# A change to a kernel

A Trainium2 kernel in raw Bass. Each change is traced through the code before it is run; then its result is given, and at the end why.

## The inputs

The reference program's inputs, by name, type and shape:

~~~text
x: float32 [3125, 256]
src: int32 [100000]
dst: int32 [100000]
edge_attr_64: float32 [100000, 64]
edge_weight: float32 [100000]
L0_gnn_W1: float32 [256, 256]
L0_gnn_att_src1: float32 [4, 64]
L0_gnn_att_dst1: float32 [4, 64]
L0_gnn_b1: float32 [256]
L0_gnn_W2: float32 [256, 256]
L0_gnn_att_src2: float32 [4, 64]
L0_gnn_att_dst2: float32 [4, 64]
L0_gnn_b2: float32 [256]
L1_gnn_Wq: float32 [256, 256]
L1_gnn_bq: float32 [256]
L1_gnn_Wk: float32 [256, 256]
L1_gnn_bk: float32 [256]
L1_gnn_Wv: float32 [256, 256]
L1_gnn_bv: float32 [256]
L2_gnn_W: float32 [320, 256]
L2_gnn_b: float32 [256]
L2_gnn_gamma: float32 [256]
L2_gnn_beta: float32 [256]
L3_gnn_W: float32 [4, 256, 64]
L3_gnn_a_self: float32 [4, 64]
L3_gnn_a_neigh: float32 [4, 64]
L3_gnn_bias: float32 [4, 64]
~~~

## The kernel

This version passes the check below. Parts that the changes do not touch are left out, as marked.

~~~python
from contextlib import ExitStack
import concourse.bass as bass
from concourse import mybir
P = 128
ALU = mybir.AluOpType
ACT = mybir.ActivationFunctionType
F32 = mybir.dt.float32
BF16 = mybir.dt.bfloat16
I32 = mybir.dt.int32
U32 = mybir.dt.uint32
AX = mybir.AxisListType
ENG = mybir.EngineType
N, D, E, DE = 3125, 256, 100000, 64
# ... lines 14 to 16 left out
STEP = 16
HALF = 8
QUAD = 4
# ... lines 20 to 25 left out
TURNS = U // STEP
TAIL = -(-(-(-E // P) + NB - 1 - (TURNS - 1) * STEP) // QUAD)
PADNODE = NP - 1
ACCW = D + 8
TABW = D + 4
MASKW = 3 * P + 1
BUFS = 3
# ... lines 33 to 40 left out
        self.sem, self.n = sem, 0
    def up(self, instruction, by=1):
# ... lines 43 to 47 left out
def gnn_kernel(nc, x_in, src_in, dst_in, attr_in, ew_in, W1, as1, ad1, b1, W2, as2, ad2, b2, Wq, bq, Wk, bk, Wv, bv,
               L2W, L2b, L2g, L2be, L3W, L3as, L3an, L3b, out, upto=99, dumps=None):
    ctx = ExitStack()
    def sb(name, shape, dt=F32, c=ctx):
        return c.enter_context(nc.sbuf_tensor(name, shape, dt))
# ... lines 53 to 61 left out
        def sem(self, name):
            s = nc.alloc_semaphore(f"{name}_{taken[0]}")
            self.sems.append(s)
            return s
# ... lines 66 to 113 left out
    def sort_by_source():
        BLOCKS = T // HALF
        with ExitStack() as c:
# ... lines 117 to 307 left out
            M = ["rank0", "compare1", "rank1", "compare0"]
# ... lines 309 to 313 left out
            WB = P + 2 * NB
            HB = HALF // 2
# ... lines 316 to 497 left out
        def __init__(self, name, ph, c, count, turns=1):
# ... lines 499 to 520 left out
    def units(o, tables=False, scatter=0, pad=0):
        od = order[o]
        with ExitStack() as c:
# ... lines 524 to 570 left out
            with nc.Block() as block:
                @block.vector
                def _(eng):
# ... lines 574 to 576 left out
                    def tile_units(l):
                        own(eng.tensor_tensor_scan(uvs(l)[0], ones_row(l), cnt[0:rows_of(l), :], 0.0, ALU.mult, ALU.add))
                        own(eng.tensor_tensor(uvs(l)[0], uvs(l)[0], cnt[0:rows_of(l), :], ALU.subtract))
                        first = ends[:, 0, :] if l == "d" else group_ends[:, 0, :]
# ... lines 581 to 584 left out
                    def lists_of_units(l):
                        k = lists.index(l)
                        to = order[l]
# ... lines 588 to 680 left out
                def _(eng):
# ... lines 682 to 688 left out
                    for j in range(UC):
                        eng.indirect_dma_start(out=rec[:, j, :, :].rearrange("p e f -> p (e f)"), out_offset=None,
                                               in_=od["recs"].rearrange("(t e) f -> t (e f)", e=P),
                                               in_offset=bass.IndirectOffsetOnAxis(ap=tuu[:, j:j + 1], axis=0))\
# ... lines 693 to 767 left out
    def renew(tag, kind, mats, w_ap, vecs=(), guard=0.0, b_aps=(), scores=None, gathered=None, stores=(), columns=None,
              addend=None, counted=None, scatter=0, pad=0):
        M = len(mats)
        H = 8 if kind == "dot_add" else 4
        F = D // H
# ... lines 773 to 775 left out
        CW = F + 2 if gat else F + 1
        width = D + 8 if scores else D
        SETS = 3 if M == 1 else 2
        with ExitStack() as c:
            W = sb(f"rn_w_{tag}", [P, 2, M * width], F32, c)
            B = sb(f"rn_b_{tag}", [P, max(1, len(b_aps)), D], F32, c)
            V = sb(f"rn_v_{tag}", [P, 2, D], F32, c)
            prod = sb(f"rn_prod_{tag}", [P, 2, 2, D], F32, c)
            R = sb(f"rn_r_{tag}", [P, max(1, len(vecs)), D], F32, c)
# ... lines 785 to 819 left out
            with nc.Block() as block:
                @block.vector
                def _(eng):
                    st = Steps(vec)
                    def did(name, b, ins):
                        st.up(ins)
                        mark[name, b] = st.n
# ... lines 827 to 863 left out
                        did("both", b, eng.tensor_tensor(agg(b), agg(b), by_head(node_a[:, b, 0:D]), ALU.add))
# ... lines 865 to 904 left out
                    def ahead(b):
                        did("ahead", b, eng.tensor_tensor(x_sb[:, b, :], x_sb[:, b, :], beta, ALU.add))
                    def out_of(b, m):
                        if m == 0:
                            eng.wait_ge(done, b + 1)
                        if counted == m:
                            to = per_head(mats[m][:, b, 0:D + 8], 8, D // 8)
                            ins = eng.tensor_tensor(to, pM[:, slot(b, m), 0:D].rearrange("p (h f) -> p h f", h=8),
                                                    B[:, m, :].rearrange("p (h f) -> p h f", h=8), ALU.add)
                        else:
                            ins = eng.tensor_tensor(mats[m][:, b, 0:D], pM[:, slot(b, m), 0:D], B[:, m, :], ALU.add)
# ... lines 916 to 952 left out
                    for i in range(-6, NB + 2):
# ... lines 954 to 962 left out
                        first, second = [], []
# ... lines 964 to 1087 left out
                def _(eng):
                    eng.wait_ge(wl, 16 * n_w)
                    def turn(b):
                        eng.wait_ge(vec, mark["scaled", b])
                        if b >= 2:
                            eng.wait_ge(relued, 2 * (b - 1))
                        for k in range(2):
                            tr = eng.transpose(pT[:, b % 2, k * P:(k + 1) * P], hn[:, b % 3, k * P:(k + 1) * P], ident[:, :])
                        tr.then_inc(turned, 1)
                    def project(b):
# ... lines 1098 to 1103 left out
                        for m in range(M):
                            for k in range(2):
                                mm = eng.matmul(pM[:, slot(b, m), 0:width], hT[:, b % 2, k, :],
# ... lines 1107 to 1116 left out
    def leave(tag, vec_, guard):
        H, F = 4, DE
        PIECE = 5
        full = N // P
        with ExitStack() as c:
            B = sb(f"lv_b_{tag}", [P, D], F32, c)
# ... lines 1123 to 1160 left out
    class Turn:
# ... lines 1162 to 1164 left out
        def plus(self, d):
            return Turn(self.i, self.k + d, self.bufs)
# ... lines 1167 to 1171 left out
        def at(self, name, turn):
            return (turn.n + self.lead) * len(self.names) + self.place[name]
# ... lines 1174 to 1178 left out
        def did(self, name, instruction):
            assert self.names[self.k] == name, (self.names[self.k], name)
            instruction.then_inc(self.sem, 1 + self.behind)
            self.k, self.behind = (self.k + 1) % len(self.names), 0
# ... lines 1183 to 1185 left out
    def attend(tag, o, table, kind, scatter=0):
        od = order[o]
        H, F = 4, D // 4
        own_max = kind == "self"
        KX = 2 if own_max else 1
        C = 4 * KX
        CW = F + KX
        W = H * CW
        R = H * STEP
# ... lines 1195 to 1207 left out
        M = ["scores", "mm0", "mm1", "mm2", "mm3", "trip1", "mm4", "mm5", "mm6", "mm7", "trip2", "mm8", "mm9", "mm10", "mm11",
             "trip3", "spread0", "trip4", "mm12", "mm13", "mm14", "mm15", "back_turned", "spread1", "joined"]
        with ExitStack() as c:
            ring = sb(f"at_ring_{tag}", [P, BUFS * STEP, TABW], F32, c)
            idx = sb(f"at_idx_{tag}", [P, BUFS, STEP], U32, c)
# ... lines 1213 to 1223 left out
            fwd = sb(f"at_fwd_{tag}", [R, P], F32, c)
            full = sb(f"at_full_{tag}", [R, P], F32, c)
            bwd = sb(f"at_bwd_{tag}", [R, P], F32, c)
# ... lines 1227 to 1229 left out
            line_f = sb(f"at_linef_{tag}", [1, H, STEP], F32, c)
            line_b = sb(f"at_lineb_{tag}", [1, H, STEP], F32, c)
            run_f = sb(f"at_runf_{tag}", [1, H, STEP], F32, c)
            run_b = sb(f"at_runb_{tag}", [1, H, STEP], F32, c)
            less = sb(f"at_less_{tag}", [R, EX + 1], F32, c)
            expd = sb(f"at_exp_{tag}", [R, EX + 1], F32, c)
            al = sb(f"at_al_{tag}", [P, KX, H, STEP], F32, c)
            hot = sb(f"at_hot_{tag}", [P, 2, QUAD, P], F32, c)
            rows = sb(f"at_rows_{tag}", [P, 2, QUAD, H, CW], F32, c)
# ... lines 1239 to 1253 left out
            vec, act, mat, fed, told, cleared = (ph.sem(n) for n in (
                "at_vector", "at_scalar", "at_tensor", "at_fed", "at_told", "at_cleared"))
            landed = [[ph.sem(f"at_landed{s}_{q}") for q in range(4)] for s in range(BUFS)]
            idx_in = [ph.sem(f"at_idx_in{s}") for s in range(BUFS)]
# ... lines 1258 to 1271 left out
            with nc.Block() as block:
                @block.sync
                def _(eng):
                    units_of = lambda t: bass.ds(t.n * STEP, STEP)
                    def feed_idx(t):
                        eng.dma_start(idx[:, t.slot, :], od["oth"][:, units_of(t)]).then_inc(idx_in[t.slot], 16)
# ... lines 1278 to 1289 left out
                    def feed_rows(t, h):
                        eng.dma_start(rows_r[:, h, :], od["relrow"][bass.ds(t.n * STEP + h * HALF, HALF), :]
                                      .rearrange("(o t) e -> o (t e)", o=1).to_broadcast([P, HALF * P])).then_inc(rows_in[h], 16)
# ... lines 1293 to 1302 left out
                    def step(t, first):
                        if not first:
                            eng.wait_ge(vec, v.at("shrink", t.plus(-1)))
                        feed_masks(t.plus(2))
                        if not first:
                            eng.wait_ge(act, s.at("hot3", t.plus(-1)))
                        feed_nrel(t.plus(1))
                        eng.wait_ge(mat, m.at("scores", t))
# ... lines 1311 to 1322 left out
                    eng.wait_ge(idx_in[0], 16 * (LAPS + 1))
# ... lines 1324 to 1326 left out
                def _(eng):
                    def gather(t, quads):
                        eng.wait_ge(idx_in[t.slot], t.lap * 16 + 16)
                        for q in range(quads):
                            eng.wait_ge(mat, m.at(f"mm{q * QUAD + QUAD - 1}", t.plus(-2)))
                            eng.sem_inc(fed, 1)
                            for u in range(q * QUAD, (q + 1) * QUAD):
                                eng.indirect_dma_start(
                                    out=ring[:, t.slot * STEP + u, :], out_offset=None, in_=table,
                                    in_offset=bass.IndirectOffsetOnAxis(ap=idx[:, t.slot, u:u + 1], axis=0))\
                                    .then_inc(landed[t.slot][q], 16)
# ... lines 1338 to 1345 left out
                def _(eng):
# ... lines 1347 to 1349 left out
                    eng.memset(line_f[:, :, 0:1], -BIG).then_inc(vec, 1)
                    eng.memset(line_b[:, :, STEP - 1:STEP], -BIG).then_inc(vec, 1)
                    eng.sem_inc(vec, 2 * len(V) - 4)
# ... lines 1353 to 1355 left out
                    def step(t, sums, scores, spreads, short=False):
                        a = t.plus(-1)
                        quads = TAIL if short and not scores else STEP // QUAD
# ... lines 1359 to 1368 left out
                        def add(*us):
                            for u in us:
# ... lines 1371 to 1373 left out
                                eng.wait_ge(mat, m.at(f"mm{u}", t))
                                done("rescale" if u < 2 else f"add{u - 2}", t)
                                to = acc2[:, u % 2, bass.ds(gs[u], 1), 0:W]
                                v.did(f"add{u}", eng.tensor_tensor(to, to, po[:, u % 4:u % 4 + 1, 0:W], ALU.add))
                        def weigh_rows(q):
                            if not sums or q >= quads:
                                return v.skip(f"rows{q}")
                            us = slice(q * QUAD, (q + 1) * QUAD)
                            v.did(f"rows{q}", eng.tensor_tensor(
                                rows[:, q % 2, :, :, 0:F],
                                ring[:, a.slot * STEP + q * QUAD:a.slot * STEP + (q + 1) * QUAD, 0:D]
                                .rearrange("p u (h f) -> p u h f", h=H),
                                pe[:, 0:R].rearrange("p (h u) -> p h u", h=H)[:, :, us].rearrange("p h u -> p u h")
                                .rearrange("p u (h o) -> p u h o", o=1).to_broadcast([P, QUAD, H, F]), ALU.mult))
                        if sums:
                            done("factor", a)
                            to = acc2[:, :, bass.ds(gs[0], 1), 0:W].rearrange("p a o (h f) -> p (a o) h f", h=H)
                            v.did("rescale", eng.tensor_tensor(to, to, factor.rearrange("p (a h o) -> p a h o", a=1, o=1).to_broadcast([P, 2, H, CW]),
                                                               ALU.mult))
                            eng.wait_ge(act, s.at("alphas", a))
# ... lines 1394 to 1397 left out
                        if scores:
                            eng.wait_ge(mat, m.at("scores", t))
# ... lines 1400 to 1405 left out
                            eng.wait_ge(masks_in[t.slot], t.lap * (16 * (H + 3)) + 16 * (H + 3))
# ... lines 1407 to 1414 left out
                            v.did("fwd", eng.tensor_tensor_scan(fwd[:, :], brk, tops_in, -BIG, ALU.add, ALU.max))
# ... lines 1416 to 1419 left out
                        if scores:
                            eng.wait_ge(mat, m.at("trip1", t))
# ... lines 1422 to 1433 left out
                        if scores:
                            eng.wait_ge(mat, m.at("trip2", t))
# ... lines 1436 to 1439 left out
                            v.did("bwd", eng.tensor_tensor_scan(bwd[:, ::-1], brk_after, full[:, ::-1], -BIG,
                                                                ALU.add, ALU.max))
# ... lines 1442 to 1445 left out
                        if scores:
                            eng.wait_ge(mat, m.at("trip3", t))
# ... lines 1448 to 1454 left out
                        if scores:
                            eng.wait_ge(mat, m.at("trip4", t))
# ... lines 1457 to 1473 left out
                        if scores:
                            eng.wait_ge(act, s.at("alphas", t))
# ... lines 1476 to 1486 left out
                def _(eng):
                    def step(t, sums, scores, spreads, short=False):
                        a = t.plus(-1)
                        quads = TAIL if short and not scores else STEP // QUAD
                        def reduce(q):
                            for j in range(QUAD):
# ... lines 1493 to 1496 left out
                                if j == 0:
                                    eng.wait_ge(vec, v.at(f"rows{q}", t))
# ... lines 1499 to 1503 left out
                        def trip(k, after, out, of, size):
# ... lines 1505 to 1507 left out
                            eng.sem_inc(told, 1)
                            m.did(f"trip{k}", eng.transpose(out, of, ident[0:size, 0:size]))
                        def spread(h, gs):
# ... lines 1511 to 1515 left out
                            for k in range(HALF):
                                u = h * HALF + k
                                mm = eng.matmul(pb[:, u, :, :].rearrange("p k c -> p (k c)"),
# ... lines 1519 to 1522 left out
                        if scores:
# ... lines 1524 to 1526 left out
                            eng.sem_inc(told, 1)
# ... lines 1528 to 1547 left out
                        if scores:
                            eng.wait_ge(act, s.at("exp", t))
                            eng.sem_inc(told, 1)
# ... lines 1551 to 1558 left out
                        if spreads:
# ... lines 1560 to 1562 left out
                            for k in range(3):
                                mm = eng.matmul(joined[0:C * STEP, :], parts[:, k, :, :].rearrange("p c u -> p (c u)"),
# ... lines 1565 to 1568 left out
                    eng.sem_inc(mat, 2 * len(M))
                    run(eng, step)
                @block.scalar
                def _(eng):
                    done = lambda name, t: eng.wait_ge(act, s.at(name, t))
                    def step(t, sums, scores, spreads, short=False):
                        a = t.plus(-1)
                        quads = TAIL if short and not scores else STEP // QUAD
                        def one_hot(q, of, free):
                            if q >= quads:
                                return s.skip(f"away{q}", f"hot{q}")
                            if free is not None:
                                eng.wait_ge(mat, free)
                            for j in range(QUAD):
                                k = q * QUAD + j
                                ins = eng.activation(hot[:, q % 2, j, :], iota_row[:, :], ACT.Abs,
# ... lines 1585 to 1589 left out
                        def extras(q, free):
                            if q >= quads:
                                return s.skip(f"ext{q}")
                            eng.wait_ge(mat, free)
                            s.did(f"ext{q}", eng.activation(
                                rows[:, q % 2, :, :, F:CW],
                                al[:, :, :, q * QUAD:(q + 1) * QUAD].rearrange("p k h u -> p u h k"), ACT.Copy))
                        def hot_rows(h):
# ... lines 1598 to 1600 left out
                            if scores:
                                eng.wait_ge(mat, m.at(f"spread{h}", a))
# ... lines 1603 to 1606 left out
                        if sums:
                            done("alphas", a)
# ... lines 1609 to 1622 left out
                        if scores:
                            eng.wait_ge(vec, v.at("shrink", t))
                            s.did("exp", eng.activation(expd[:, :], less[:, :], ACT.Exp))
                            eng.wait_ge(mat, m.at("back_turned", t))
                            s.did("alphas", eng.activation(al[:, :, :, :].rearrange("p k h u -> p (k h u)"), pe[:, 0:KX * R],
                                                           ACT.Copy))
                            eng.wait_ge(nrel_in[t.slot], t.lap * 16 + 16)
                            one_hot(0, t, m.at("mm11", t) if sums else None)
                        else:
                            s.skip("exp", "alphas", "away0", "hot0")
                        if spreads:
                            eng.wait_ge(mat, m.at("spread1", t))
                            s.did("parts", eng.activation(parts[:, :, :, :],
                                                          pb[:, :, :, :].rearrange("p u k c -> p k c u"), ACT.Copy))
                            n = t.plus(1)
                            for q in range(TAIL if short else STEP // QUAD):
                                eng.wait_ge(landed[n.slot][q], n.lap * 64 + 64)
                            if scores:
                                eng.wait_ge(mat, m.at("scores", t))
                            s.did("picked", eng.activation(
                                picked[:, :, :], ring[:, n.slot * STEP:(n.slot + 1) * STEP, D:TABW]
                                .rearrange("p u h -> p h u"), ACT.Copy))
                            eng.wait_ge(mat, m.at("joined", t))
# ... lines 1646 to 1652 left out
    def attend_dot(tag, o, table, k_tab, scatter):
        od = order[o]
        H, F = 8, D // 8
        CW = F + 1
        W = H * CW
        R = H * STEP
        BUF = 2
        PAIRS = STEP // 2
        EVEN = TURNS // BUF - 1
        V = ["prod0", "prod1", "rows0", "dot0", "rows1", "factor", "rescale", "prod2", "prod3", "dot1", "add0", "add1", "add2", "add3",
             "prod4", "prod5", "dot2", "prod6", "prod7", "dot3", "add4", "fwd", "add5", "add6", "add7",
             "col1", "carried", "carry", "add8", "add9", "full", "bwd", "add10", "add11", "col2", "back",
             "add12", "add13", "top", "under", "shrink", "add14", "add15"]
        B = ["rows2", "rows3"]
        A = ["away1", "hot1", "away2", "hot2", "far_r0", "hot_r0", "away3", "hot3", "far_r1", "hot_r1", "exp", "alphas",
             "away0", "hot0"]
        M = ["keys2", "keys3", "mm0", "mm1", "mm2", "mm3", "keys4", "keys5", "mm4", "mm5", "keys6", "keys7", "mm6", "mm7",
             "scores", "trip1", "mm8", "mm9", "trip2", "mm10", "mm11", "trip3", "mm12", "mm13",
             "trip4", "mm14", "mm15", "next0", "next1", "back_turned"]
        with ExitStack() as c:
            ring = sb(f"ad_ring_{tag}", [P, BUF * STEP, D + W], F32, c)
            idx = sb(f"ad_idx_{tag}", [P, BUF, STEP], U32, c)
            nrel = sb(f"ad_nrel_{tag}", [P, BUF, STEP], F32, c)
            masks = sb(f"ad_masks_{tag}", [R, BUF, P + 1], F32, c)
            totf = sb(f"ad_totf_{tag}", [1, BUF, H, STEP], F32, c)
            totb = sb(f"ad_totb_{tag}", [1, BUF, H, STEP], F32, c)
            tot_last = sb(f"ad_totl_{tag}", [1, BUF], F32, c)
            rows_r = sb(f"ad_rr_{tag}", [P, 2, HALF * P], BF16, c)
            hot_r = sb(f"ad_hr_{tag}", [P, 2, HALF * P], F32, c)
            prod = sb(f"ad_prod_{tag}", [P, QUAD, D], F32, c)
            dots = sb(f"ad_dots_{tag}", [P, H, STEP], F32, c)
            fwd = sb(f"ad_fwd_{tag}", [R, P], F32, c)
# ... lines 1685 to 1689 stand in the diff
            run_f = sb(f"ad_runf_{tag}", [1, H, STEP], F32, c)
            run_b = sb(f"ad_runb_{tag}", [1, H, STEP], F32, c)
            less = sb(f"ad_less_{tag}", [R, P + 1], F32, c)
            expd = sb(f"ad_exp_{tag}", [R, P + 1], F32, c)
            al = sb(f"ad_al_{tag}", [P, H, HALF], F32, c)
            hot = sb(f"ad_hot_{tag}", [P, 2, QUAD, P], F32, c)
            po = ps(f"ad_po_{tag}", [P, 4, 512], c)
            pk = ps(f"ad_pk_{tag}", [P, 2, 512], c)
            tt = ps(f"ad_tt_{tag}", [P, 512], c)
            pe = ps(f"ad_pe_{tag}", [P, 512], c)
            spare = pe[:, 2 * P:4 * P]
            factor = pe[:, R + H:R + 2 * H]
            logits = tt[:, 0:P]
            row1, row3 = tt[0:1, P:P + R], tt[0:1, 2 * P:2 * P + R]
            col2, col4 = tt[0:R, 2 * P + R:2 * P + R + 1], tt[0:R, 2 * P + R + 1:2 * P + R + 2]
            row1_h, row3_h = (r.rearrange("o (h u) -> o h u", h=H) for r in (row1, row3))
            line = lambda ap: ap.rearrange("o h u -> o (h u)")
            ph = Phase()
            vec, act, mat, wtd, fed, told = (
                ph.sem(n) for n in ("ad_vector", "ad_scalar", "ad_tensor", "ad_weighted", "ad_fed", "ad_told"))
            landed = [[ph.sem(f"ad_landed{b}_{q}") for q in range(4)] for b in range(BUF)]
            idx_in = [ph.sem(f"ad_idx_in{b}") for b in range(BUF)]
            nrel_in = [ph.sem(f"ad_nrel_in{b}") for b in range(BUF)]
# ... lines 1713 to 1718 stand in the diff
            def run(step):
                step(turn(0, 0), False, True, True)
                with step.eng.Fori(0, EVEN) as i:
                    for k in range(1, BUF + 1):
                        step(turn(i, k), True, True, True)
                step(last(1), True, True, True)
                step(last(2), True, True, False, True)
                step(last(3), True, False, False, True)
            with nc.Block() as block:
                @block.sync
                def _(eng):
                    units_of = lambda t: bass.ds(t.n * STEP, STEP)
                    def feed_idx(t):
                        eng.dma_start(idx[:, t.slot, :], od["oth"][:, units_of(t)]).then_inc(idx_in[t.slot], 16)
                    def feed_nrel(t):
                        eng.dma_start(nrel[:, t.slot, :], od["nrel"][:, units_of(t)]).then_inc(nrel_in[t.slot], 16)
                    def feed_masks(t):
                        for h in range(H):
                            eng.dma_start(masks[h * STEP:(h + 1) * STEP, t.slot, :], od["masks"][units_of(t), P:2 * P + 1])\
                                .then_inc(masks_in[t.slot], 16)
                        for w, to in ((0, totf[:, t.slot, :, 1:STEP]), (1, totb[:, t.slot, :, 0:STEP - 1])):
                            eng.dma_start(to, od["totals"][w:w + 1, bass.ds(t.n * STEP + w, STEP - 1)]
                                          .rearrange("w (o u) -> w o u", o=1).to_broadcast([1, H, STEP - 1]))\
# ... lines 1742 to 1744 left out
                    def feed_rows(t, h):
                        eng.dma_start(rows_r[:, h, :], od["relrow"][bass.ds(t.n * STEP + h * HALF, HALF), :]
                                      .rearrange("(o t) e -> o (t e)", o=1).to_broadcast([P, HALF * P])).then_inc(rows_in[h], 16)
                    for k in range(BUF):
# ... lines 1749 to 1756 left out
                    def step(t, first, more):
                        if not first:
                            eng.wait_ge(vec, v.at("shrink", t.plus(-1)))
                        feed_masks(t.plus(1))
                        if more:
                            eng.wait_ge(vec, v.at("dot3", t))
                            feed_idx(t.plus(2))
                            eng.wait_ge(act, s.at("hot_r0", t))
                            feed_rows(t.plus(2), 0)
                        if not first:
                            eng.wait_ge(act, s.at("hot3", t))
                        feed_nrel(t.plus(1))
                        if more:
                            eng.wait_ge(act, s.at("hot_r1", t))
                            feed_rows(t.plus(2), 1)
                    moving.feed(eng, 0, 0)
                    step(turn(0, 0), True, True)
                    with eng.Fori(0, EVEN) as i:
                        for k in range(1, BUF + 1):
                            step(turn(i, k), False, True)
                    step(last(1), False, False)
# ... lines 1778 to 1818 stand in the diff
                    done = lambda name, t: eng.wait_ge(vec, v.at(name, t))
                    eng.memset(totf[:, :, :, 0:1], -BIG).then_inc(vec, 1)
                    eng.memset(totb[:, :, :, STEP - 1:STEP], -BIG).then_inc(vec, 1)
                    eng.memset(line_f[:, :, 0:1], -BIG).then_inc(vec, 1)
                    eng.memset(line_b[:, :, STEP - 1:STEP], -BIG).then_inc(vec, 1)
                    eng.memset(acc2[:, 0, :, :], 0.0).then_inc(vec, 1)
                    eng.memset(acc2[:, 1, :, :], 0.0).then_inc(vec, len(V) - 5)
                    def step(t, sums, scores, spreads, short=False):
                        a = t.plus(-1)
                        scored = TAIL if short else STEP // QUAD
                        quads = TAIL if short and not scores else STEP // QUAD
                        brk = masks[:, t.slot, 0:P]
                        brk_after = masks[:, t.slot, P:0:-1]
                        gs = []
                        def groups(first, count):
                            if sums:
                                gs.extend(nc.values_load_multi_w_load_instructions(
                                    od["gof"][0:1, bass.ds(a.n * STEP + first, count)], engines=[ENG.DVE], min_val=0, max_val=NB,
                                    skip_runtime_bounds_check_because="the table is clamped to NB on the chip")[1])
                        def add(*us):
                            for u in us:
                                if not sums or u >= quads * QUAD:
                                    v.skip(f"add{u}")
                                    continue
                                eng.wait_ge(mat, m.at(f"mm{u}", t))
                                done("rescale" if u < 2 else f"add{u - 2}", t)
                                to = acc2[:, u % 2, bass.ds(gs[u], 1), 0:W]
                                v.did(f"add{u}", eng.tensor_tensor(to, to, po[:, u % 4:u % 4 + 1, 0:W], ALU.add))
                        def weigh_rows(q):
                            if not sums:
                                return v.skip(f"rows{q}")
                            us = slice(q * QUAD, (q + 1) * QUAD)
                            to = ring[:, a.slot * STEP + q * QUAD:a.slot * STEP + (q + 1) * QUAD, D:D + W]\
                                .rearrange("p u (h f) -> p u h f", h=H)
                            v.did(f"rows{q}", eng.tensor_tensor(
                                to, to, pe[:, 0:R].rearrange("p (h u) -> p h u", h=H)[:, :, us].rearrange("p h u -> p u h")
                                .rearrange("p u (h o) -> p u h o", o=1).to_broadcast([P, QUAD, H, CW]), ALU.mult))
                        def products(p):
# ... lines 1857 to 1859 left out
                            if p % 2 == 0:
                                eng.wait_ge(landed[t.slot][q], t.lap * 64 + 64)
                                if q or sums:
                                    done(f"dot{q - 1}" if q else "dot3", t if q else a)
                            eng.wait_ge(mat, m.at(f"keys{p}", t) if p >= 2 else m.at(f"next{p}", a))
                            v.did(f"prod{p}", eng.tensor_tensor(
                                prod[:, (p % 2) * 2:(p % 2) * 2 + 2, :], ring[:, u:u + 2, 0:D],
                                pk[:, p % 2, :].rearrange("p (u d) -> p u d", u=2), ALU.mult))
# ... lines 1868 to 1876 left out
                        if sums:
                            eng.wait_ge(mat, m.at("back_turned", a))
                            eng.wait_ge(act, s.at("alphas", a))
                        weigh_rows(0)
                        groups(0, HALF)
                        dot(0)
                        weigh_rows(1)
                        groups(HALF, HALF)
                        if sums:
# ... lines 1886 to 1889 left out
                            to = acc2[:, :, bass.ds(gs[0], 1), 0:W].rearrange("p a o (h f) -> p (a o) h f", h=H)
                            v.did("rescale", eng.tensor_tensor(to, to, factor.rearrange("p (a h o) -> p a h o", a=1, o=1).to_broadcast([P, 2, H, CW]),
                                                               ALU.mult))
# ... lines 1893 to 1905 left out
                        if scores:
                            eng.wait_ge(mat, m.at("scores", t))
                            eng.wait_ge(masks_in[t.slot], t.lap * (16 * (H + 3)) + 16 * (H + 3))
                            v.did("fwd", eng.tensor_tensor_scan(fwd[:, :], brk, logits, -BIG, ALU.add, ALU.max))
# ... lines 1910 to 1912 left out
                        if scores:
                            eng.wait_ge(mat, m.at("trip1", t))
# ... lines 1915 to 1925 left out
                        if scores:
                            eng.wait_ge(mat, m.at("trip2", t))
                            v.did("full", eng.tensor_tensor_scan(full[:, :], brk, logits, col2, ALU.add, ALU.max))
                            done("full", t)
                            v.did("bwd", eng.tensor_tensor_scan(bwd[:, ::-1], brk_after, full[:, ::-1], -BIG,
                                                                ALU.add, ALU.max))
# ... lines 1932 to 1934 left out
                        if scores:
                            eng.wait_ge(mat, m.at("trip3", t))
# ... lines 1937 to 1944 left out
                        if scores:
                            eng.wait_ge(mat, m.at("trip4", t))
# ... lines 1947 to 1963 left out
                def _(eng):
                    def step(t, sums, scores, spreads, short=False):
                        a = t.plus(-1)
                        scored = TAIL if short else STEP // QUAD
                        quads = TAIL if short and not scores else STEP // QUAD
# ... lines 1969 to 1973 left out
                        def spread(p):
                            for u in range(2 * p, 2 * p + 2):
                                mm = eng.matmul(pk[:, p % 2, (u % 2) * D:(u % 2 + 1) * D],
# ... lines 1977 to 1996 left out
                        def reduce(*us):
                            for u in us:
# ... lines 1999 to 2002 left out
                                if j == 0:
                                    if q < 2:
                                        eng.wait_ge(vec, v.at(f"rows{q}", t))
                                    else:
                                        eng.wait_ge(wtd, g.at(f"rows{q}", t))
# ... lines 2008 to 2012 left out
                        def trip(k, after, out, of, size):
# ... lines 2014 to 2016 left out
                            eng.sem_inc(told, 1)
# ... lines 2018 to 2029 left out
                        if scores:
                            keep_busy(eng, spare, 12)
                            eng.wait_ge(vec, v.at(f"dot{scored - 1}", t))
                            eng.sem_inc(told, 1)
# ... lines 2034 to 2047 left out
                        if scores:
                            eng.wait_ge(act, s.at("exp", t))
                            eng.sem_inc(told, 1)
# ... lines 2051 to 2059 left out
                def _(eng):
                    done = lambda name, t: eng.wait_ge(act, s.at(name, t))
                    def step(t, sums, scores, spreads, short=False):
                        a = t.plus(-1)
                        scored = TAIL if short else STEP // QUAD
                        quads = TAIL if short and not scores else STEP // QUAD
                        def one_hot(q, of, free):
                            if q >= quads:
                                return s.skip(f"away{q}", f"hot{q}")
                            if free is not None:
                                eng.wait_ge(mat, free)
                            for j in range(QUAD):
                                k = q * QUAD + j
                                ins = eng.activation(hot[:, q % 2, j, :], iota_row[:, :], ACT.Abs,
# ... lines 2074 to 2078 left out
                        def hot_rows(h):
# ... lines 2080 to 2082 left out
                            if scores:
                                eng.wait_ge(mat, m.at(f"keys{4 * h + 3}", t))
# ... lines 2085 to 2099 left out
                        if scores:
                            eng.wait_ge(vec, v.at("shrink", t))
                            s.did("exp", eng.activation(expd[:, :], less[:, :], ACT.Exp, scale=float(F) ** -0.5))
                            eng.wait_ge(mat, m.at("back_turned", t))
# ... lines 2104 to 2107 left out
                            eng.wait_ge(nrel_in[t.slot], t.lap * 16 + 16)
# ... lines 2109 to 2117 left out
        ph = Phase()
# ... lines 2119 to 2126 left out
    def adder(eng, i, n, per, vec, gs, own, sums, out_ps, width, wait_mm):
        last = {0: -1, 1: 0}
        def add(q):
            for j in range(QUAD):
                wait_mm(q * QUAD + j)
                eng.wait_ge(vec, i * per + (per + last[j % 2]))
                g = bass.ds(gs[q * QUAD + j], 1)
                to = sums[j % 2][:, g, 0:width]
# ... lines 2135 to 2137 left out
    def aggregate_edges(tag, o, table, we_ap):
# ... lines 2139 to 2141 left out
        with ExitStack() as c:
            ring = sb(f"ae_ring_{tag}", [P, STEP, D], F32, c)
            idx = sb(f"ae_idx_{tag}", [P, STEP], U32, c)
# ... lines 2145 to 2151 left out
            pause = sb(f"ae_pause_{tag}", [P, STEP, P], F32, c)
# ... lines 2153 to 2157 left out
            seen, fed = ph.sem("ae_seen"), ph.sem("ae_fed")
            far = ph.sem("ae_far")
            paused = ph.sem("ae_paused")
            told, warmed = ph.sem("ae_told"), ph.sem("ae_warmed")
            landed = [ph.sem(f"ae_landed{k}") for k in range(STEP)]
# ... lines 2163 to 2165 left out
            with nc.Block() as block:
                @block.gpsimd
                def _(eng):
                    def gather(i, quads):
                        eng.wait_ge(paused, i * STEP + STEP)
                        for q in range(quads):
                            eng.wait_ge(copied, i * (STEP // QUAD) + q + 1)
                            eng.wait_ge(summed, i * STEP + (q * QUAD + QUAD))
                            eng.sem_inc(fed, 1)
                            for k in range(q * QUAD, (q + 1) * QUAD):
                                eng.indirect_dma_start(out=ring[:, k, :], out_offset=None, in_=table,
                                                       in_offset=bass.IndirectOffsetOnAxis(ap=idx[:, k:k + 1], axis=0))\
                                    .then_inc(landed[k], 16)
                                eng.memset(pause[:, k, :], 0.0).then_inc(paused, 1)
                    eng.sem_inc(paused, STEP)
# ... lines 2181 to 2202 left out
                def _(eng):
                    eng.activation(msg[:, 0, 0, 0:1], eps[:, :], ACT.Silu).then_inc(warmed, 1)
                    eng.wait_ge(warmed, 1)
                    def feed(i, q):
                        eng.sem_inc(seen, 1)
# ... lines 2208 to 2211 left out
                    def act_turn(i, more):
# ... lines 2213 to 2219 left out
                        def one_hots(q):
                            eng.wait_ge(summed, i * STEP + (q * QUAD + 3 * QUAD))
                            for j in range(QUAD):
                                ins = eng.activation(hot[:, q % 2, j, :], iota_row[:, :], ACT.Abs,
                                                     bias=nrel[:, q * QUAD + j:q * QUAD + j + 1])
                            ins.then_inc(far, 1)
# ... lines 2226 to 2252 left out
                def _(eng):
# ... lines 2254 to 2256 left out
                    def sum_turn(i, quads):
# ... lines 2258 to 2261 left out
                        def own(ins, wait=True):
                            ins.then_inc(vec, 1)
# ... lines 2264 to 2289 left out
                def _(eng):
# ... lines 2291 to 2293 left out
                    def turn(i, q):
                        eng.wait_ge(featin[q], i * 64 + 64)
                        eng.sem_inc(told, 1)
                        for j in range(QUAD):
                            mm = eng.transpose(pT[0:DE, q % 2, j * P:(j + 1) * P], feat[:, q * QUAD + j, :], ident[:, :])
                        mm.then_inc(turned, 1)
                    def project(i, q):
                        eng.wait_ge(evac, i * 4 + q + 1)
                        eng.wait_ge(vec, i * per + (12, per + 1, per + 2, per + 7)[q])
                        for j in range(QUAD):
                            mm = eng.matmul(pM[:, j // 2, (j % 2) * D:(j % 2 + 1) * D], featT[:, q % 2, j, :], We[:, :],
# ... lines 2305 to 2347 left out
    for tag, kind, W, vs, vd, n in (("0a", None, W1, as1, ad1, 64), ("0b", "gat", W2, as2, ad2, 68)):
# ... lines 2349 to 2392 left out
~~~

## The check

Each version is built for the chip and then run in the instruction-level simulator with its race detector on. The run must end, and the outputs must be finite and agree with the reference within bounds. A version can fail by a data race, a semaphore race, a deadlock, NaN or inf, wrong values, a read of memory that it has not written, or a refusal by the build. The simulator fills memory that was never written with NaN and refuses most reads of bytes that still belong to an earlier tile.

## Change 1, to the kernel above

~~~diff
--- before.py
+++ after.py
@@ -1683,7 +1683,8 @@
             dots = sb(f"ad_dots_{tag}", [P, H, STEP], F32, c)
             fwd = sb(f"ad_fwd_{tag}", [R, P], F32, c)
             full = sb(f"ad_full_{tag}", [R, P], F32, c)
-            bwd = sb(f"ad_bwd_{tag}", [R, P], F32, c)
+            bwd = fwd
+            pause = sb(f"ad_pause_{tag}", [P, QUAD, P], mybir.dt.uint8, c)
             top = sb(f"ad_max_{tag}", [R, P], F32, c)
             line_f = sb(f"ad_linef_{tag}", [1, H, STEP], F32, c)
             line_b = sb(f"ad_lineb_{tag}", [1, H, STEP], F32, c)
@@ -1713,6 +1714,7 @@
             masks_in = [ph.sem(f"ad_masks_in{b}") for b in range(BUF)]
             rows_in = [ph.sem(f"ad_rows_in{h}") for h in range(2)]
             v, s, m, g = Ops(vec, V, 1), Ops(act, A, 1), Ops(mat, M, 1), Ops(wtd, B, 0)
+            paused = ph.sem("ad_paused")
             moving = Scatter("ad", ph, c, scatter)
             turn = lambda i, k: Turn(i, k, BUF)
             last = lambda k: Turn(EVEN, k, BUF)
@@ -1778,41 +1780,59 @@
                     moving.wait(eng, 0, 0)
                 @block.gpsimd
                 def _(eng):
-                    def weigh_rows(q, t):
-                        if q == 2:
-                            eng.wait_ge(act, s.at("alphas", t.plus(-1)))
-                        u = t.plus(-1).slot * STEP + q * QUAD
-                        to = ring[:, u:u + QUAD, D:D + W].rearrange("p u (h f) -> p u h f", h=H)
-                        g.did(f"rows{q}", eng.tensor_tensor(
-                            to, to, al[:, :, (q - 2) * QUAD:(q - 1) * QUAD].rearrange("p h u -> p u h")
-                            .rearrange("p u (h o) -> p u h o", o=1).to_broadcast([P, QUAD, H, CW]), ALU.mult))
-                    def gather(t, more=True, quads=STEP // QUAD):
+                    def weigh_rows(t, first, count):
+                        u, k, q = t.plus(-1).slot * STEP + first, first - HALF, first // QUAD
+                        to = ring[:, u:u + count, D:D + W].rearrange("p u (h f) -> p u h f", h=H)
+                        ins = eng.tensor_tensor(
+                            to, to, al[:, :, k:k + count].rearrange("p h u -> p u h")
+                            .rearrange("p u (h o) -> p u h o", o=1).to_broadcast([P, count, H, CW]), ALU.mult)
+                        if (first + count) % QUAD == 0:
+                            g.did(f"rows{q}", ins)
+                    def gather(t, first, count, paces=True):
+                        for u in range(first, first + count):
+                            eng.indirect_dma_start(
+                                out=ring[:, t.slot * STEP + u, :], out_offset=None, in_=table,
+                                in_offset=bass.IndirectOffsetOnAxis(ap=idx[:, t.slot, u:u + 1], axis=0))\
+                                .then_inc(landed[t.slot][u // QUAD], 16)
+                            if paces:
+                                eng.memset(pause[:, u % QUAD, :], 0).then_inc(paused, 1)
+                    def freed(t, q):
+                        eng.wait_ge(mat, m.at(f"mm{q * QUAD + QUAD - 1}", t.plus(-1)))
+                        eng.sem_inc(fed, 1)
+                    def ahead(t):
                         eng.wait_ge(idx_in[t.slot], t.lap * 16 + 16)
-                        for q in range(quads):
-                            eng.wait_ge(mat, m.at(f"mm{q * QUAD + QUAD - 1}", t.plus(-1)))
-                            eng.sem_inc(fed, 1)
-                            for u in range(q * QUAD, (q + 1) * QUAD):
-                                eng.indirect_dma_start(
-                                    out=ring[:, t.slot * STEP + u, :], out_offset=None, in_=table,
-                                    in_offset=bass.IndirectOffsetOnAxis(ap=idx[:, t.slot, u:u + 1], axis=0))\
-                                    .then_inc(landed[t.slot][q], 16)
-                            if q == 0 and more:
-                                weigh_rows(3, t.plus(-1))
+                        for q in range(STEP // QUAD):
+                            freed(t, q)
+                            gather(t, q * QUAD, QUAD, False)
+                    def between(n, quads):
+                        t = n.plus(1)
+                        eng.wait_ge(act, s.at("alphas", n.plus(-1)))
+                        weigh_rows(n, 8, 2)
+                        eng.wait_ge(idx_in[t.slot], t.lap * 16 + 16)
+                        freed(t, 0)
+                        gather(t, 0, 2, False)
+                        weigh_rows(n, 10, 2)
+                        gather(t, 2, 2, False)
+                        weigh_rows(n, 12, QUAD)
+                        for q in range(1, quads):
+                            eng.wait_ge(paused, n.n * (STEP - QUAD) + (q * QUAD - QUAD))
+                            freed(t, q)
+                            gather(t, q * QUAD, QUAD)
                     g.skip("rows2", "rows3")
                     eng.sem_inc(wtd, 2)
                     g.behind = 0
-                    gather(turn(0, 0), False)
-                    gather(turn(0, 1), False)
+                    eng.sem_inc(paused, STEP - QUAD)
+                    ahead(turn(0, 0))
+                    ahead(turn(0, 1))
                     with eng.Fori(0, TURNS // BUF - 1) as i:
-                        for k in range(BUF):
-                            weigh_rows(2, turn(i, k + 1))
-                            gather(turn(i, k + 2))
-                    weigh_rows(2, last(1))
-                    gather(last(2), quads=TAIL)
+                        for k in range(1, BUF + 1):
+                            between(turn(i, k), STEP // QUAD)
+                    between(last(1), TAIL)
+                    eng.wait_ge(act, s.at("alphas", last(1)))
                     for q in (2, 3):
-                        weigh_rows(q, last(2))
+                        weigh_rows(last(2), q * QUAD, QUAD)
                     for q in range(2, TAIL):
-                        weigh_rows(q, last(3))
+                        weigh_rows(last(3), q * QUAD, QUAD)
                     moving.send(eng, 0, 0, range(scatter))
                 @block.vector
                 def _(eng):
~~~

### Trace

1. The hunks in order.
 - Hunk 1: `bwd = fwd` aliases two [R, P] F32 tiles. `pause`, [P, QUAD, P] uint8, is added.
 - Hunk 2: a semaphore `paused` is added.
 - Hunk 3 rewrites the gpsimd block. `weigh_rows` takes (t, first, count). `gather` takes a range and may issue paced memsets. `freed` holds the mm wait and the `fed` increment. `ahead` covers turns 0 and 1, and `between` the rest. The drain at the end changes. It touches `ring`, `al`, `idx`, `landed`, `wtd`, `fed`, `paused` and `pause`.

2. Space. The old `bwd` took 128*4 = 512 bytes in each partition. `pause` takes 4*128*1 = 512 bytes. The sum does not move. One more semaphore in a phase that prints about two dozen fits the 256 on the core, of which some are reserved.

3. Does the alias destroy `fwd` before its last reader? The writer is `v.did("fwd", ... fwd[:, :], brk, logits ...)`. In the order of V, "full" and "bwd" come later. "full" is printed reading `brk`, `logits` and `col2`, not `fwd`. The scan "bwd" reads `full[:, ::-1]` and writes the alias. The tensor engine's trip1 follows "fwd"; its operand is left out, but its place and the carry chain fit a column of `fwd`. The vector engine executes `eng.wait_ge(mat, m.at("trip1", t))` and later the trip2 wait before "bwd". A trip1 read is therefore complete. The lines for "col1", "carried" and "carry" are left out, yet any read they make of `fwd` precedes "bwd" on the same engine, and trip2 consumes their result. A later reader of the forward values would have to stand in "col2", "back", "top", "under" or "shrink", and "full" already holds the forward maxima with the carry.

4. The other direction: can "fwd" of t+1 overwrite `bwd` still being read? trip3 reads after "bwd", and the vector waits for `m.at("trip3", t)`. "top" is a vector instruction before "shrink" of t. "fwd" of t+1 waits for `m.at("scores", t+1)`, and the tensor engine issues scores only after `v.at(f"dot{scored - 1}", t)`, a vector count past every "shrink" of the previous turn. All increments of `vec` up to that value have landed, so the alias is closed both ways.

5. `paused` by hand. The start adds 12, taking turn.n as i*BUF + k.
 - First `between(turn(0, 1))`, n = 1. At q=1 the wait is 12 + 0 = 12, met by the start. Four memsets take the count to 16. q=2 waits 16, then the count is 20. q=3 waits 20, then it is 24.
 - n = 2: q=1 waits 24, met exactly by all earlier memsets. A middle n = 25 starts at 300 and ends at 312.
 - last(1): n = 49 and 588 is waited for. The count then is 12 + 48*12 = 588.

 Every wait demands the full count issued so far, so no alternative subset can satisfy it. `pause[:, u % QUAD, :]` is rewritten only after its previous four writes completed. Nobody reads `pause`. A uint8 memset of SBUF is within what GpSimd does.

6. The turns. -(-E // P) = 782. `od["gof"]` values reach NB, which for 3125 nodes is 25. 782 + 24 = 806 units. Line 25 gives TURNS = U // STEP and U is left out, but 806 units need 51 turns, and the score steps (0, 1..2*EVEN, last(1), last(2)) cover 2*(TURNS//2)+1 = 51. So EVEN = 24 and TAIL = ceil((806 - 800)/4) = 2.

7. Gathers: `ahead` fills turns 0 and 1. `between(n)` fills n+1 for n = 1..48, giving turns 2..49. `between(last(1), TAIL)` fills turn 50, quads 0 and 1. Each quad issues four DMAs adding 16 to `landed[t.slot][u // QUAD]`. Quad 0 is split as u = 0,1 and u = 2,3, still 64 in total. The reader `t.lap * 64 + 64` fits.

8. Is a ring slot overwritten too early? Turn n+1 shares the slot of turn n-1. Its rows are consumed by the mm's of step n. `freed(t, q)` waits `mm{q*4+3}` at t-1 = n. For quad 0 one call precedes both halves. For q = 1..3 the call precedes each gather. `idx_in` of t is waited for before the first gather, and `feed_idx(t.plus(2))` is issued only after dot3 of t, so the indices are not replaced while in use.

9. Could the interleave deadlock? `freed(t, 0)` waits for mm3(n), which needs rows0 from the vector engine, not `wtd`. mm7 needs rows1. mm11 needs rows2, given by `weigh_rows(n, 10, 2)` before q=2. mm15 needs rows3, given by `weigh_rows(n, 12, QUAD)` before q=1. If alphas(n) waits for rows3(n), that comes after mm3(n), which in turn needs alphas(n-1) and not alphas(n). No cycle appears.

10. The split weighing. For first=8, q=2, k=0, (8+2)%4 = 2: no increment. For first=10, k=2, 12%4 = 0: `g.did("rows2")`. The first half carries no semaphore of its own. Does mm8 or mm9 see it complete? The Trainium skill's GPSIMD page says core k begins N+1 only after finishing its share of N, and an instruction completes only when all eight cores are done. Both halves use the same partitions, and by these two rules completion of the second covers the first. The halves touch disjoint units, 8-9 and 10-11, and `al` columns 0-1 and 2-3. The last, first=12, uses k=4..7, inside HALF = 8. Only the race detector's credit for this order is not printed; for the scalar and tensor engines the code already increments only on the last of a group.

11. Waits removed with the old `if q == 2`. The old form waited for alphas of t-1 on every rows2. `between` keeps it once, before 8,2. For last(2) there is `eng.wait_ge(act, s.at("alphas", last(1)))`. For last(3) no wait for alphas(last(2)) stands before `weigh_rows(last(3), q * QUAD, QUAD)`. Would that read stale `al`? The loop is `for q in range(2, TAIL)`, and by step 6 TAIL = 2, so it is empty. The missing wait is never exercised.

12. Count of `wtd`: 2 at the start for turn 0, then two per turn for n = 1..49 and two for last(2). The order rows2, rows3 is unchanged, so the name assertion holds. In last(3) the tensor engine reduces only quads below 2, which use the vector's rows0 and rows1.

13. Shapes: `to` is [P, 2, H, CW] with the broadcast `al` slice [P, 2, H, CW]. Both are in SBUF, legal for GpSimd.

14. Weighing. No fault was found that is certain. The riskiest new access is the unsignalled `weigh_rows(n, 8, 2)` read by mm8 and mm9, closed by the increment on `weigh_rows(n, 10, 2)` and in-order completion. Next is the alias, closed by the trip1 and trip3 waits. The forecast is a pass, with a data race as the residual risk.

Verdict before the run: it passes the check (chance of passing: 84 in 100).

### Result

The version passed the check.

## Why change 1 passed

A near version failed with a data race:

~~~text
RaceCondition: Serialization hazard (Pool instruction with Q7 core 2 writing SBUF partitions 32-47 then Pool instruction with Q7 core 0 writing SBUF partitions 32-47): the earlier instruction is Pool instruction #2315 and engine Pool is only synchronized with Pool instructions through #2276 when the current instruction issues; two Q7 cores both reading, or both writing, the same 16 SBUF partitions at the same time can corrupt data and hang the Pool engine (seen on trn2 hardware). Make the Pool engine wait for the earlier instruction's completion before it issues the current one.
Earlier instruction:
[cut]
~~~

From that version to this one:

~~~diff
--- before.py
+++ after.py
@@ -1684,11 +1684,11 @@
             fwd = sb(f"ad_fwd_{tag}", [R, P], F32, c)
             full = sb(f"ad_full_{tag}", [R, P], F32, c)
-            bwd = sb(f"ad_bwd_{tag}", [R, P], F32, c)
+            bwd = fwd
+            pause = sb(f"ad_pause_{tag}", [P, QUAD, P], mybir.dt.uint8, c)
             top = sb(f"ad_max_{tag}", [R, P], F32, c)
-            lines = sb(f"ad_lines_{tag}", [P, 4, H * STEP], F32, c)
-            line_f = lines[0:1, 0, :].rearrange("o (h u) -> o h u", h=H)
-            line_b = lines[0:1, 1, :].rearrange("o (h u) -> o h u", h=H)
-            run_f = lines[0:1, 2, :].rearrange("o (h u) -> o h u", h=H)
-            run_b = lines[0:1, 3, :].rearrange("o (h u) -> o h u", h=H)
+            line_f = sb(f"ad_linef_{tag}", [1, H, STEP], F32, c)
+            line_b = sb(f"ad_lineb_{tag}", [1, H, STEP], F32, c)
+            run_f = sb(f"ad_runf_{tag}", [1, H, STEP], F32, c)
+            run_b = sb(f"ad_runb_{tag}", [1, H, STEP], F32, c)
             less = sb(f"ad_less_{tag}", [R, P + 1], F32, c)
             expd = sb(f"ad_exp_{tag}", [R, P + 1], F32, c)
@@ -1796,6 +1796,5 @@
                                 .then_inc(landed[t.slot][u // QUAD], 16)
                             if paces:
-                                k, at = (u - QUAD) // 3, 32 + 32 * ((u - QUAD) % 3)
-                                eng.memset(lines[at:at + 1, k, :], 0.0).then_inc(paused, 1)
+                                eng.memset(pause[:, u % QUAD, :], 0).then_inc(paused, 1)
                     def freed(t, q):
                         eng.wait_ge(mat, m.at(f"mm{q * QUAD + QUAD - 1}", t.plus(-1)))
@@ -1811,5 +1810,4 @@
                         weigh_rows(n, 8, 2)
                         eng.wait_ge(idx_in[t.slot], t.lap * 16 + 16)
-                        eng.wait_ge(paused, n.n * (STEP - QUAD))
                         freed(t, 0)
                         gather(t, 0, 2, False)
@@ -1818,4 +1816,5 @@
                         weigh_rows(n, 12, QUAD)
                         for q in range(1, quads):
+                            eng.wait_ge(paused, n.n * (STEP - QUAD) + (q * QUAD - QUAD))
                             freed(t, q)
                             gather(t, q * QUAD, QUAD)
~~~

The riskiest addition is the Pool memset that paces the gathers. It follows `weigh_rows(n, 12, QUAD)`, and at q=1 no wait on that instruction stands between them: the wait on `paused` covers only memsets issued before it, and the wait in `freed` is for mm7, which needs rows1 and not rows3.

What keeps it right is `pause[:, u % QUAD, :]`. It starts at partition 0 and spans all 128, as do the `to` and `al` operands of `weigh_rows`. Each Q7 core therefore has the same 16 partitions in both instructions and takes them in its own order.

The near version used `lines[at:at + 1, k, :]` with `at` at 32, 64 or 96. Cores are counted from the operand's start, so core 0 wrote partition 32, while a 128-partition instruction has core 2 write 32-47. That is the message's pair. The earlier instruction #2315 is likely `weigh_rows(n, 12, QUAD)`; the message does not name it. Its Pool synchronization reached only #2276. The rule comes from the message; the GPSIMD page adds that consecutive Pool instructions are no barrier between cores.

The reused bytes of `pause` are also covered by `n.n * (STEP - QUAD) + (q * QUAD - QUAD)`, which demands every earlier memset. The new `pause` without that wait was not run. The `bwd = fwd` alias held in this run; the near version's failure does not concern it.

On a chip. No chip run of this version is shown, and a pass in the simulator leaves that open.

The trace in hindsight. The forecast was right. One detail of step 6 is false: by the listing, `TURNS = U // STEP` stands on line 26, since lines 20 to 25 are left out. Nothing rests on it. The recount agrees: 12 + 48*12 = 588 at last(1), 24 as EVEN, 2 as TAIL, turns 2 to 49 filled in the loop and 50 after it. Step 10 came nearest to the deciding rule, since it matched cores and partitions, but only for the two halves of `weigh_rows`. Step 5 passed the memset as "within what GpSimd does" and never compared its start partition with that of `weigh_rows`, so the main risk stayed unexamined. Step 3 rested on left-out readers of `fwd`, and step 6 on the left-out U. The pass settles for the checker the doubt about the unsignalled first half in step 10 and the alias.

To carry over. When a small Pool instruction is added beside unsynchronized Pool work, compare the start partitions of both operands: where both are read or both are written and their partitions overlap, a different start puts different Q7 cores on the same 16 partitions, and a wait on another Pool instruction's earlier count does not cover the pair.
